# Chunk accumulation moved to a strided reduce with a carry slot in the row buffers, and the start-up work of the vector and scalar engines re-interleaved

A Trainium2 kernel in raw Bass, reviewed for correctness before it was run.

## The reference

~~~python
import numpy as np
import jax
import jax.numpy as jnp
def _softmax(x, axis=-1):
    return jax.nn.softmax(x, axis=axis)
def _gelu(x):
    return jax.nn.gelu(x, approximate=True)
def _silu(x):
    return jax.nn.silu(x)
def _sigmoid(x):
    return jax.nn.sigmoid(x)
def _layernorm(x, axis=-1, eps=1e-05):
    m = jnp.mean(x, axis=axis, keepdims=True)
    v = jnp.var(x, axis=axis, keepdims=True)
    return (x - m) / jnp.sqrt(v + eps)
def _scatter_add(tgt, idx, src, axis=0):
    return tgt.at[idx].add(src)
def _segment_sum(src, seg, n):
    return jax.ops.segment_sum(src, seg, n)
kernel_name = 'mk_rec_standalone_d1_rec_r8_a6f00c'
def setup_inputs(seed: int=0):
    np.random.seed(seed)
    _w = jnp.asarray
    def _rec_inputs():
        import jax
        import jax.numpy as jnp
        _rk = jax.random.key(seed)
        r_sequence_ids = jax.random.randint(jax.random.fold_in(_rk, 1), (1024, 200), 35, 109962, jnp.int32)
        return r_sequence_ids
    r_sequence_ids = _rec_inputs()
    def _L0_rec_setup():
        import jax, jax.numpy as jnp
        import numpy as np
        N_ITEMS = 12500
        HIDDEN = 512
        BATCH = 64
        SEQ = 200
        key = jax.random.key(seed)
        k1, k2, k3 = jax.random.split(key, 3)
        sequence_ids = jax.random.randint(k1, (BATCH, SEQ), 0, 13750, dtype=jnp.int64 if jax.config.jax_enable_x64 else jnp.int32)
        emb_table = jax.random.normal(k2, (N_ITEMS, HIDDEN), dtype=jnp.float32) * 0.02
        proj_w = jax.random.normal(k3, (HIDDEN, N_ITEMS), dtype=jnp.float32) * 0.02
        proj_b = jnp.zeros((N_ITEMS,), dtype=jnp.float32)
        return {'sequence_ids': sequence_ids, 'emb_table': emb_table, 'proj_w': proj_w, 'proj_b': proj_b}
    _L0_rec_all = _L0_rec_setup()
    _L0_rec_in = {k: v for k, v in _L0_rec_all.items() if k in ('emb_table', 'proj_w', 'proj_b')}
    del _L0_rec_all
    return {'r_sequence_ids': r_sequence_ids, 'L0_rec_emb_table': _L0_rec_in['emb_table'], 'L0_rec_proj_w': _L0_rec_in['proj_w'], 'L0_rec_proj_b': _L0_rec_in['proj_b']}
def reference(r_sequence_ids, L0_rec_emb_table, L0_rec_proj_w, L0_rec_proj_b):
    import jax
    import jax.numpy as jnp
    def _L0_rec_ref(sequence_ids, emb_table, proj_w, proj_b):
        import jax, jax.numpy as jnp
        import numpy as np
        N_ITEMS = 12500
        HIDDEN = 512
        BATCH = 64
        SEQ = 200
        valid = sequence_ids < emb_table.shape[0]
        safe_ids = jnp.where(valid, sequence_ids, 0)
        seq_emb = emb_table[safe_ids]
        seq_emb = seq_emb * valid[..., None].astype(seq_emb.dtype)
        denom = jnp.maximum(valid.sum(axis=1, keepdims=True).astype(seq_emb.dtype), 1.0)
        user_repr = seq_emb.sum(axis=1) / denom
        logits = user_repr @ proj_w + proj_b
        return logits
    y = _L0_rec_ref(r_sequence_ids, L0_rec_emb_table, L0_rec_proj_w, L0_rec_proj_b)
    return y
_drawn_inputs = setup_inputs
def setup_inputs(seed=0):
    import zlib
    import numpy as np
    out = dict(_drawn_inputs(seed))
    spreads = {'L0_rec_proj_b': (0.0, 0.1)}
    factors = {'L0_rec_emb_table': 2.918, 'L0_rec_proj_w': 2.914}
    for name, (base, spread) in spreads.items():
        noise = np.random.default_rng([zlib.crc32(name.encode()), seed]).standard_normal(out[name].shape)
        drawn = base * np.exp(spread * noise) if base else spread * noise
        out[name] = jnp.asarray(drawn.astype(out[name].dtype))
    for name, factor in factors.items():
        out[name] = (out[name] * factor).astype(out[name].dtype)
    return out
~~~

## The kernel before

This version passed the check below.

~~~python
import concourse.bass as bass
from concourse import mybir
from contextlib import ExitStack
def mean_embedding_projection(nc, ids, table, proj, bias, out, FAST=36,
                              JOIN=(0, 6, 11, 16, 21, 26, 31, 36)):
    F32, F32R, BF16 = mybir.dt.float32, mybir.dt.float32r, mybir.dt.bfloat16
    I32, U32 = mybir.dt.int32, mybir.dt.uint32
    ALU, ACT, AX = mybir.AluOpType, mybir.ActivationFunctionType, mybir.AxisListType
    P = 128
    USERS, SEQ = ids.shape
    ITEMS, HID = table.shape
    TILES = USERS // P
    K = HID // P
    TOP = 8
    BW = 500
    NB = ITEMS // BW
    CH = 4
    BACK = 2
    TURNS = TOP // BACK
    LISTED = -(-FAST // TOP) * TOP
    PARTS = FAST // CH
    CHUNKS = PARTS * TILES
    BLOCKS = JOIN[-1] + NB
    RAW, SPLIT, BIAS, STAGE, ROWS, LISTS = 2, 4, 3, 2, 4, 2
    POOL_TILES = 4
    BANKS = 6
    LEAD_W = 5
    LEAD_BIAS = 2
    PART_AT = (0, 32, 64)
    BIAS_ROWS = PART_AT[-1] + NB
    LEAD_LOW = SPLIT - 1
    MORE = -(-(SEQ - FAST) // TOP)
    AGAIN = LISTED - FAST
    KEY_OPS = 4
    SORT_OPS = KEY_OPS + 2 * (LISTED // TOP)
    assert NB <= PART_AT[1] and BIAS_ROWS <= P
    assert CH == 4 and PARTS >= 3 and NB * BW == ITEMS and PARTS * CH == FAST and TOP % CH == 0 and PARTS * POOL_TILES % ROWS == 0
    assert len(JOIN) == TILES and JOIN[0] == 0 and TILES % POOL_TILES == 0 and POOL_TILES % LISTS == 0
    def tiles(q):
        here = [t for t in range(TILES) if JOIN[t] <= q < JOIN[t] + NB]
        return here[0], len(here)
    def after_block(q):
        return sum(tiles(x)[1] for x in range(q + 1))
    most_tiles = max(tiles(q)[1] for q in range(BLOCKS))
    def due(q):
        def step(c):
            t, j = divmod(c, PARTS)
            return max(0, JOIN[t - 1] - 2 - (j + 1) * (JOIN[t - 1] - JOIN[t]) // PARTS)
        return [c for c in range(PARTS, CHUNKS) if step(c) == q]
    assert sorted(sum(map(due, range(BLOCKS)), [])) == list(range(PARTS, CHUNKS))
    def gathered(c):
        return CH * (c // ROWS + 1)
    w_view = proj.rearrange("(k p) n -> p k n", p=P)
    out_view = out.rearrange("(m p) n -> p m n", p=P)
    ids_view = ids.rearrange("(m p) s -> p m s", p=P)
    bias_view = bias.rearrange("(b n) -> b n", n=BW)
    ctx = ExitStack()
    with ctx:
        def sb(name, shape, dt):
            return ctx.enter_context(nc.sbuf_tensor(name, shape, dt))
        def sem(name):
            return ctx.enter_context(nc.semaphore(name))
        ids_sb = sb("ids_sb", [P, TILES, SEQ], I32)
        shift = sb("shift", [P, SEQ], F32)
        key = sb("key", [P, SEQ], F32)
        top = sb("top", [P, LISTED], F32)
        index = sb("index", [P, LISTS, LISTED], U32)
        count = sb("count", [P, TILES], F32)
        count1 = sb("count1", [P, TILES], F32)
        inv_count = sb("inv_count", [P, TILES], F32)
        limit = sb("limit", [P, MORE], I32)
        over = sb("over", [P, TILES, MORE], F32)
        ones = sb("ones", [P, 1], F32)
        zero = sb("zero", [P, 1], F32)
        hit = sb("hit", [1, TILES, MORE], F32)
        rounds_f = sb("rounds_f", [1, 2 * TILES], F32)
        need = sb("need", [1, 2 * TILES], I32)
        rows = sb("rows", [P, ROWS, CH, HID], F32)
        sums = sb("sums", [P, CH, HID], F32)
        total = sb("total", [P, HID], F32)
        mean = sb("mean", [P, HID], F32)
        ident = sb("ident", [P, P], F32)
        mean_hi = sb("mean_hi", [P, TILES, K * P], F32R)
        mean_lo = sb("mean_lo", [P, TILES, K * P], F32R)
        fb_key = sb("fb_key", [P, SEQ + AGAIN], F32)
        fb_top = sb("fb_top", [P, TOP], F32)
        fb_index = sb("fb_index", [P, TOP], U32)
        fb_rows = sb("fb_rows", [P, BACK + 1, HID], F32)
        w_raw = sb("w_raw", [P, RAW, K, BW], F32)
        w_hi = sb("w_hi", [P, SPLIT, K, BW], F32R)
        w_lo = sb("w_lo", [P, SPLIT, K, BW], F32R)
        bias_raw = sb("bias_raw", [BIAS_ROWS, BW], F32)
        bias_parts = sb("bias_parts", [BIAS_ROWS, BW], BF16)
        pick = sb("pick", [BIAS_ROWS, NB], BF16)
        bias_sb = sb("bias_sb", [P, BIAS, BW], F32)
        stage = sb("stage", [P, STAGE, most_tiles, BW], F32)
        valid = stage[:, 0].rearrange("p m n -> p (m n)")[:, 0:TILES * SEQ].rearrange("p (t s) -> p t s", t=TILES)
        acc = ctx.enter_context(nc.psum_tensor("acc", [P, BANKS, 512], F32))
        turned = ctx.enter_context(nc.psum_tensor("turned", [P, K * P], F32))
        overs = turned[0:1]
        spread = ctx.enter_context(nc.psum_tensor("spread", [P, 512], F32))
        s_ids0 = sem("first_ids_loaded")
        s_ids = sem("ids_loaded")
        s_const = sem("constants_set")
        s_ident = sem("identity_built")
        s_sort = sem("sort_steps")
        s_index = sem("index_ready")
        s_count = sem("count_steps")
        s_overs = sem("overs_summed")
        s_need = sem("needs_ready")
        s_zeroed = sem("chunks_zeroed")
        s_rows = [sem(f"rows_gathered{i}") for i in range(ROWS)]
        s_summed = sem("chunks_summed")
        s_folded = sem("sums_folded")
        s_mean = sem("means_ready")
        s_turned = sem("means_turned")
        s_mean_hi = sem("mean_hi_ready")
        s_mean_lo = sem("mean_lo_ready")
        s_fb = [sem(f"branch_steps{t}") for t in range(TILES)]
        s_fb_go = sem("branch_index_ready")
        s_fb_rows = sem("branch_rows_gathered")
        s_pool_passed = sem("pool_passed")
        s_dve_passed = sem("dve_passed")
        s_raw = [sem(f"w_loaded{i}") for i in range(RAW)]
        s_bias_zero = sem("bias_rows_zeroed")
        s_bias_raw = sem("bias_loaded")
        s_bias_hi = sem("bias_high_ready")
        s_bias_parts = sem("bias_split_steps")
        s_pick = sem("pick_steps")
        s_spread = sem("bias_spread")
        s_bias = sem("bias_ready")
        s_w_hi = sem("w_hi_ready")
        s_w_lo = sem("w_lo_ready")
        s_product = sem("products_done")
        s_moved = sem("banks_freed")
        s_stored = [sem(f"stored{i}") for i in range(STAGE)]
        block = ctx.enter_context(nc.Block())
        def further(engine, t):
            return (engine.value_load(need[0:1, bass.ds(t + TILES, 1)], min_val=0, max_val=MORE),
                    engine.value_load(need[0:1, bass.ds(t, 1)], min_val=0, max_val=MORE * TILES))
        @block.sync
        def _(sp):
            def load_w(q):
                if q >= RAW:
                    sp.wait_ge(s_w_lo, q - RAW + 1)
                sp.dma_start(w_raw[:, q % RAW], w_view[:, :, bass.ts(q % NB, BW)]).then_inc(s_raw[q % RAW], 16)
            sp.dma_start(ids_sb[:, 0], ids_view[:, 0]).then_inc(s_ids0, 16)
            sp.dma_start(ids_sb[:, 1:], ids_view[:, 1:]).then_inc(s_ids, 16)
            sp.wait_ge(s_bias_zero, 1)
            for at in PART_AT:
                sp.dma_start(bias_raw[at:at + NB], bias_view).then_inc(s_bias_raw, 16)
            for q in range(LEAD_W):
                load_w(q)
            for q in range(BLOCKS):
                if q + LEAD_W < BLOCKS:
                    load_w(q + LEAD_W)
                first, n = tiles(q)
                sp.wait_ge(s_moved, BANKS + after_block(q))
                sp.dma_start(out_view[:, first:first + n, bass.ts(q % NB, BW)],
                             stage[:, q % STAGE, 0:n]).then_inc(s_stored[q % STAGE], 16)
            for i in range(STAGE):
                sp.wait_ge(s_stored[i], 16 * len(range(i, BLOCKS, STAGE)))
        @block.gpsimd
        def _(pool):
            def alone():
                pool.sem_inc(s_pool_passed, 1)
            pool.memset(ident[:], 0.0).then_inc(s_ident, 1)
            pool.wait_ge(s_ident, 1)
            pool.affine_select(out=ident[:], in_=ident[:], compare_op=ALU.not_equal, fill=1.0, base=0,
                               pattern=[[-1, P]], channel_multiplier=1).then_inc(s_ident, 1)
            pool.iota(limit[:], pattern=[[TOP, MORE]], base=FAST, channel_multiplier=0).then_inc(s_ident, 1)
            def gather(dst, column):
                return pool.indirect_dma_start(
                    out=dst, out_offset=None, in_=table,
                    in_offset=bass.IndirectOffsetOnAxis(ap=column, axis=0),
                    bounds_check=ITEMS - 1, oob_is_err=False)
            with pool.Fori(0, TILES // POOL_TILES) as i:
                for tt in range(POOL_TILES):
                    t = POOL_TILES * i + tt
                    for j in range(PARTS):
                        buf = (PARTS * tt + j) % ROWS
                        if CH * j % TOP == 0:
                            pool.wait_ge(s_index, LISTED // TOP * t + (CH * j // TOP + 1))
                        pool.wait_ge(s_zeroed, PARTS * t + (j + 1))
                        alone()
                        for c in range(CH):
                            gather(rows[:, buf, c, :], index[:, tt % LISTS, CH * j + c:CH * j + c + 1]).then_inc(
                                s_rows[buf], 16)
                    pool.wait_ge(s_need, 1)
                    rounds, rounds_before = further(pool, t)
                    with pool.If(rounds > 0):
                        with pool.Fori(0, rounds) as r:
                            for turn in range(TURNS):
                                pool.wait_ge(s_fb_go, TURNS * (rounds_before + r) + (turn + 1))
                                alone()
                                for c in range(BACK):
                                    gather(fb_rows[:, c, :], fb_index[:, BACK * turn + c:BACK * turn + c + 1]).then_inc(
                                        s_fb_rows, 16)
        @block.scalar
        def _(act):
            def clear(c):
                if c >= ROWS:
                    act.wait_ge(s_summed, c - ROWS + 1)
                nc.scalar.activation(rows[:, c % ROWS].rearrange("p c d -> p (c d)"),
                                     zero[:, 0:1].to_broadcast([P, CH * HID]), ACT.Copy).then_inc(s_zeroed, 1)
            def w_high(q):
                if q >= SPLIT:
                    act.wait_ge(s_product, after_block(q - SPLIT))
                act.wait_ge(s_raw[q % RAW], 16 * (q // RAW + 1))
                nc.scalar.activation(w_hi[:, q % SPLIT], w_raw[:, q % RAW], ACT.Copy).then_inc(s_w_hi, 1)
            def mean_high(t):
                act.wait_ge(s_turned, t + 1)
                nc.scalar.activation(mean_hi[:, t], turned[:], ACT.Copy).then_inc(s_mean_hi, 1)
            def bias_copy(q):
                act.wait_ge(s_spread, q + 1)
                if q >= BIAS:
                    act.wait_ge(s_moved, BANKS + after_block(q - BIAS))
                nc.scalar.activation(bias_sb[:, q % BIAS], spread[:, 0:BW], ACT.Copy).then_inc(s_bias, 1)
            act.wait_ge(s_const, 1)
            for c in range(ROWS):
                clear(c)
            act.wait_ge(s_bias_raw, 16 * len(PART_AT))
            nc.scalar.activation(bias_parts[:], bias_raw[:], ACT.Copy).then_inc(s_bias_hi, 1)
            for q in range(RAW):
                w_high(q)
            for c in range(PARTS):
                clear(c + ROWS)
                if RAW <= c + 1 < SPLIT:
                    w_high(c + 1)
                if c < LEAD_BIAS:
                    bias_copy(c)
            mean_high(0)
            for q in range(BLOCKS):
                if q + LEAD_BIAS < BLOCKS:
                    bias_copy(q + LEAD_BIAS)
                for c in due(q):
                    if c + ROWS < CHUNKS:
                        clear(c + ROWS)
                if q + SPLIT < BLOCKS:
                    w_high(q + SPLIT)
                if q + 2 in JOIN:
                    mean_high(JOIN.index(q + 2))
        @block.vector
        def _(dve):
            def alone():
                dve.sem_inc(s_dve_passed, 1)
            def keys(dst, t, step, at):
                dve.tensor_scalar(shift[:], ids_sb[:, t], 0.0, float(ITEMS), ALU.is_lt, ALU.mult).then_inc(step, 1)
                dve.wait_ge(step, at + 1)
                dve.tensor_tensor(dst, shift[:], ids_sb[:, t], ALU.add).then_inc(step, 1)
                dve.wait_ge(step, at + 2)
                dve.tensor_scalar(dst, dst, 0.0, -1.0, ALU.max, ALU.mult).then_inc(step, 1)
                dve.wait_ge(step, at + 3)
                dve.tensor_scalar(dst, dst, float(ITEMS), 0.0, ALU.add, ALU.max).then_inc(step, 1)
                dve.wait_ge(step, at + 4)
            def sort(t):
                at = SORT_OPS * t
                keys(key[:], t, s_sort, at)
                for r in range(LISTED // TOP):
                    eight = top[:, TOP * r:TOP * (r + 1)]
                    dve.max(eight, key[:]).then_inc(s_sort, 1)
                    dve.wait_ge(s_sort, at + KEY_OPS + 2 * r + 1)
                    dve.tensor_scalar(index[:, t % LISTS, TOP * r:TOP * (r + 1)], eight, -1.0, float(ITEMS),
                                      ALU.mult, ALU.add).then_inc(s_index, 1)
                    dve.match_replace(key[:], eight, key[:], -1.0).then_inc(s_sort, 1)
                    dve.wait_ge(s_sort, at + KEY_OPS + 2 * r + 2)
            def add_chunk(c):
                t, j = divmod(c, PARTS)
                if j == 0:
                    return
                if j == 1:
                    dve.wait_ge(s_rows[(c - 1) % ROWS], 16 * gathered(c - 1))
                else:
                    dve.wait_ge(s_summed, c)
                dve.wait_ge(s_rows[c % ROWS], 16 * gathered(c))
                dve.tensor_tensor(sums[:], rows[:, (c - 1) % ROWS] if j == 1 else sums[:], rows[:, c % ROWS],
                                  ALU.add).then_inc(s_summed, 2 if j == 1 else 1)
                if j == PARTS - 1:
                    half = CH // 2
                    dve.wait_ge(s_summed, c + 1)
                    dve.tensor_tensor(sums[:, 0:half], sums[:, 0:half], sums[:, half:], ALU.add).then_inc(s_folded, 1)
                    dve.wait_ge(s_folded, 2 * t + 1)
                    dve.tensor_tensor(total[:], sums[:, 0], sums[:, 1], ALU.add).then_inc(s_folded, 1)
            def mean_of(t):
                dve.wait_ge(s_folded, 2 * (t + 1))
                rounds, rounds_before = further(dve, t)
                with dve.If(rounds > 0):
                    keys(fb_key[:, 0:SEQ], t, s_fb[t], 0)
                    at = KEY_OPS
                    for r in range(LISTED // TOP):
                        dve.max(fb_top[:], fb_key[:, 0:SEQ]).then_inc(s_fb[t], 1)
                        dve.wait_ge(s_fb[t], at + 2 * r + 1)
                        dve.match_replace(fb_key[:, 0:SEQ], fb_top[:], fb_key[:, 0:SEQ], -1.0).then_inc(s_fb[t], 1)
                        dve.wait_ge(s_fb[t], at + 2 * r + 2)
                    at += 2 * (LISTED // TOP) + 1
                    dve.tensor_copy(fb_key[:, SEQ:], fb_top[:, TOP - AGAIN:]).then_inc(s_fb[t], 1)
                    dve.wait_ge(s_fb[t], at)
                    per_round = 2 * TURNS + 2
                    with dve.Fori(0, rounds) as r:
                        step = per_round * r + at
                        dve.max(fb_top[:], fb_key[:]).then_inc(s_fb[t], 1)
                        dve.wait_ge(s_fb[t], step + 1)
                        alone()
                        dve.match_replace(fb_key[:], fb_top[:], fb_key[:], -1.0).then_inc(s_fb[t], 1)
                        dve.tensor_scalar(fb_index[:], fb_top[:], -1.0, float(ITEMS), ALU.mult, ALU.add)
                        for turn in range(TURNS):
                            dve.memset(fb_rows[:, 0:BACK, :], 0.0).then_inc(s_fb_go, 1)
                            done = TURNS * (rounds_before + r) + (turn + 1)
                            dve.wait_ge(s_fb_rows, 16 * BACK * done)
                            dve.tensor_reduce(fb_rows[:, BACK, :],
                                              fb_rows[:, 0:BACK, :].rearrange("p c d -> p d c"),
                                              AX.X, ALU.add).then_inc(s_fb[t], 1)
                            dve.wait_ge(s_fb[t], step + (2 + 2 * turn + 1))
                            dve.tensor_tensor(total[:], total[:], fb_rows[:, BACK, :], ALU.add).then_inc(s_fb[t], 1)
                            dve.wait_ge(s_fb[t], step + (2 + 2 * turn + 2))
                            alone()
                dve.tensor_scalar(mean[:], total[:], inv_count[:, t:t + 1], None, ALU.mult).then_inc(s_mean, 1)
            def mean_low(t):
                dve.wait_ge(s_mean_hi, t + 1)
                dve.tensor_tensor(mean_lo[:, t], turned[:], mean_hi[:, t].bitcast(F32), ALU.subtract).then_inc(
                    s_mean_lo, 1)
            def w_low(q):
                dve.wait_ge(s_w_hi, q + 1)
                dve.tensor_tensor(w_lo[:, q % SPLIT], w_raw[:, q % RAW], w_hi[:, q % SPLIT].bitcast(F32),
                                  ALU.subtract).then_inc(s_w_lo, 1)
            def move_out(q):
                first, n = tiles(q)
                dve.wait_ge(s_bias, q + 1)
                if q >= STAGE:
                    dve.wait_ge(s_stored[q % STAGE], 16 * (q // STAGE))
                for r in range(after_block(q) - n, after_block(q)):
                    m = r - (after_block(q) - n)
                    dve.wait_ge(s_product, r + 1)
                    dve.tensor_tensor(stage[:, q % STAGE, m], acc[:, r % BANKS, 0:BW],
                                      bias_sb[:, q % BIAS], ALU.add).then_inc(s_moved, 1)
            dve.memset(zero[:], 0.0).then_inc(s_const, 1)
            dve.memset(bias_raw[:], 0.0).then_inc(s_bias_zero, 1)
            dve.memset(ones[:], 1.0).then_inc(s_moved, BANKS)
            dve.wait_ge(s_ids0, 16)
            sort(0)
            dve.wait_ge(s_ident, 2)
            low, lowest = (slice(at, at + NB) for at in PART_AT[1:])
            dve.tensor_tensor(pick[:], ident[0:BIAS_ROWS, 0:NB], ident[0:BIAS_ROWS, low], ALU.add).then_inc(s_pick, 1)
            dve.wait_ge(s_pick, 1)
            dve.tensor_tensor(pick[:], pick[:], ident[0:BIAS_ROWS, lowest], ALU.add).then_inc(s_pick, 1)
            dve.wait_ge(s_bias_hi, 1)
            dve.tensor_tensor(bias_parts[low], bias_raw[low], bias_parts[low], ALU.subtract)
            dve.tensor_tensor(bias_raw[lowest], bias_raw[lowest], bias_parts[lowest], ALU.subtract).then_inc(s_bias_parts, 1)
            dve.wait_ge(s_bias_parts, 1)
            dve.tensor_copy(bias_parts[lowest], bias_raw[lowest]).then_inc(s_bias_parts, 1)
            dve.wait_ge(s_bias_parts, 2)
            dve.tensor_tensor(bias_parts[lowest], bias_raw[lowest], bias_parts[lowest], ALU.subtract).then_inc(
                s_bias_parts, 1)
            dve.wait_ge(s_ids, 16)
            sort(1)
            dve.tensor_scalar(valid, ids_sb[:], float(ITEMS), None, ALU.is_lt).then_inc(s_count, 1)
            dve.wait_ge(s_count, 1)
            dve.tensor_reduce(count[:], valid, AX.X, ALU.add).then_inc(s_count, 1)
            dve.wait_ge(s_count, 2)
            dve.wait_ge(s_ident, 3)
            dve.tensor_tensor(over[:], count[:].rearrange("p (t o) -> p t o", o=1).to_broadcast([P, TILES, MORE]),
                              limit[:].rearrange("p (o r) -> p o r", o=1).to_broadcast([P, TILES, MORE]),
                              ALU.is_gt).then_inc(s_count, 1)
            dve.tensor_scalar(count1[:], count[:], 1.0, None, ALU.max).then_inc(s_count, 1)
            dve.wait_ge(s_count, 4)
            dve.reciprocal(inv_count[:], count1[:]).then_inc(s_count, 1)
            add_chunk(0)
            w_low(0)
            dve.wait_ge(s_count, 5)
            dve.wait_ge(s_overs, 1)
            dve.tensor_scalar(hit[:].rearrange("o t r -> o (t r)"), overs[0:1, 0:TILES * MORE], 1.0, None,
                              ALU.min).then_inc(s_count, 1)
            dve.wait_ge(s_count, 6)
            dve.memset(rounds_f[:, 0:1], 0.0)
            for t in range(1, TILES):
                dve.tensor_reduce(rounds_f[:, t:t + 1], hit[:, 0:t].rearrange("o t r -> o (t r)"), AX.X, ALU.add)
            dve.tensor_reduce(rounds_f[:, TILES:], hit[:], AX.X, ALU.add).then_inc(s_count, 1)
            dve.wait_ge(s_count, 7)
            dve.tensor_copy(need[:], rounds_f[:]).then_inc(s_need, 1)
            dve.wait_ge(s_need, 1)
            for c in range(1, PARTS):
                add_chunk(c)
                if c < LEAD_LOW:
                    w_low(c)
            mean_of(0)
            mean_low(0)
            for q in range(BLOCKS):
                for c in due(q):
                    add_chunk(c)
                    if c % PARTS == 0 and c // PARTS + 1 < TILES:
                        sort(c // PARTS + 1)
                if q + 2 in JOIN:
                    mean_of(JOIN.index(q + 2))
                if q + LEAD_LOW < BLOCKS:
                    w_low(q + LEAD_LOW)
                move_out(q)
                if q + 2 in JOIN:
                    mean_low(JOIN.index(q + 2))
        @block.tensor
        def _(pe):
            def turn(t):
                pe.wait_ge(s_mean, t + 1)
                if t:
                    pe.wait_ge(s_mean_lo, t)
                for k in range(K):
                    last = nc.tensor.transpose(turned[:, k * P:(k + 1) * P], mean[:, k * P:(k + 1) * P], ident[:])
                last.then_inc(s_turned, 1)
            def spread_bias(q, j):
                if q:
                    pe.wait_ge(s_bias, j + q)
                block = (j + q) % NB
                nc.tensor.matmul(spread[:, 0:BW], pick[:, bass.ds(block, 1)].to_broadcast([BIAS_ROWS, P]), bias_parts[:],
                                 start=True, stop=True).then_inc(s_spread, 1)
            def products(q, j):
                first, n = tiles(q)
                if q + LEAD_BIAS < BLOCKS:
                    spread_bias(q + LEAD_BIAS, j)
                pe.wait_ge(s_w_lo, j + (q + 1))
                buf = (j + q) % SPLIT
                for m in range(n):
                    r = j * n + (after_block(q) - n + m)
                    pe.wait_ge(s_moved, r + 1)
                    bank = acc[:, bass.ds(r % BANKS, 1), 0:BW].rearrange("p o n -> p (o n)")
                    for k in range(K):
                        hi, lo = (x[:, first + m, k * P:(k + 1) * P] for x in (mean_hi, mean_lo))
                        high, low = (x[:, bass.ds(buf, 1), k].rearrange("p o n -> p (o n)") for x in (w_hi, w_lo))
                        nc.tensor.matmul(bank, hi, high, start=k == 0, stop=False)
                        nc.tensor.matmul(bank, hi, low, start=False, stop=False)
                        last = nc.tensor.matmul(bank, lo, high, start=False, stop=k == K - 1)
                    last.then_inc(s_product, 1)
            pe.wait_ge(s_count, 3)
            pe.wait_ge(s_moved, BANKS)
            nc.tensor.matmul(overs[0:1, 0:TILES * MORE], ones[:], over[:].rearrange("p t r -> p (t r)"),
                             start=True, stop=True).then_inc(s_overs, 1)
            pe.wait_ge(s_pick, 2)
            pe.wait_ge(s_bias_parts, 3)
            for q in range(LEAD_BIAS):
                spread_bias(q, 0)
            pe.wait_ge(s_ident, 2)
            turn(0)
            q = 0
            while q < BLOCKS:
                first, n = tiles(q)
                pe.wait_ge(s_mean_lo, first + n)
                if q + 1 in JOIN:
                    turn(JOIN.index(q + 1))
                run = 1
                while q + run < BLOCKS and tiles(q + run) == (first, n) and q + run + 1 not in JOIN \
                        and q + run != BLOCKS - LEAD_BIAS:
                    run += 1
                if run > 1:
                    with pe.Fori(0, run) as j:
                        products(q, j)
                else:
                    products(q, 0)
                q += run
_INS = ["r_sequence_ids", "L0_rec_emb_table", "L0_rec_proj_w", "L0_rec_proj_b"]
def kernel(**inputs):
    import numpy as _np
    import concourse.bacc as _bacc
    from concourse import mybir as _mybir
    from concourse.bass_utils import run_bass_kernel_spmd as _run
    nc = _bacc.Bacc("TRN2", target_bir_lowering=False, num_devices=1)
    arrays, args = {}, []
    for name in _INS:
        a = _np.ascontiguousarray(inputs[name])
        arrays[f"in_{name}_dram"] = a
        args.append(nc.dram_tensor(f"in_{name}_dram", a.shape, _mybir.dt.from_np(a.dtype), kind="ExternalInput").ap())
    shape = (arrays["in_r_sequence_ids_dram"].shape[0], arrays["in_L0_rec_proj_w_dram"].shape[1])
    args.append(nc.dram_tensor("out_0_dram", shape, _mybir.dt.float32, kind="ExternalOutput").ap())
    mean_embedding_projection(nc, *args)
    r = _run(nc, [arrays], core_ids=[0])
    return r.results[0]["out_0_dram"]
~~~

## The change

Each gathered chunk of four embedding rows is now summed by one `tensor_reduce` that also folds in the running sum. That running sum travels in an extra slot 0 of the next row buffer and ends in `total`, so the separate accumulator, its fold steps and `s_folded` go away. The start-up is rearranged so that the first chunks are summed as soon as they arrive, with counting, the second sort and the branch counts placed between chunks, and the first weight splits and the bias copies placed there by `HIGH_AFTER`, `LOW_AFTER` and `BIAS_AFTER`.

~~~diff
--- before.py
+++ after.py
@@ -28,14 +28,15 @@
     LEAD_BIAS = 2
     PART_AT = (0, 32, 64)
     BIAS_ROWS = PART_AT[-1] + NB
     LEAD_LOW = SPLIT - 1
+    HIGH_AFTER, LOW_AFTER, BIAS_AFTER = (5, 7), (4, 5, 7), (2, 3)
     MORE = -(-(SEQ - FAST) // TOP)
     AGAIN = LISTED - FAST
     KEY_OPS = 4
     SORT_OPS = KEY_OPS + 2 * (LISTED // TOP)
     assert NB <= PART_AT[1] and BIAS_ROWS <= P
-    assert CH == 4 and PARTS >= 3 and NB * BW == ITEMS and PARTS * CH == FAST and TOP % CH == 0 and PARTS * POOL_TILES % ROWS == 0
+    assert NB * BW == ITEMS and PARTS * CH == FAST and TOP % CH == 0 and PARTS * POOL_TILES % ROWS == 0
     assert len(JOIN) == TILES and JOIN[0] == 0 and TILES % POOL_TILES == 0 and POOL_TILES % LISTS == 0
     def tiles(q):
         here = [t for t in range(TILES) if JOIN[t] <= q < JOIN[t] + NB]
         return here[0], len(here)
@@ -72,12 +73,11 @@
         over = sb("over", [P, TILES, MORE], F32)
         ones = sb("ones", [P, 1], F32)
         zero = sb("zero", [P, 1], F32)
         hit = sb("hit", [1, TILES, MORE], F32)
-        rounds_f = sb("rounds_f", [1, 2 * TILES], F32)
+        sums = sb("sums", [1, 2 * TILES], F32)
         need = sb("need", [1, 2 * TILES], I32)
-        rows = sb("rows", [P, ROWS, CH, HID], F32)
-        sums = sb("sums", [P, CH, HID], F32)
+        rows = sb("rows", [P, ROWS, CH + 1, HID], F32)
         total = sb("total", [P, HID], F32)
         mean = sb("mean", [P, HID], F32)
         ident = sb("ident", [P, P], F32)
         mean_hi = sb("mean_hi", [P, TILES, K * P], F32R)
@@ -110,9 +110,8 @@
         s_need = sem("needs_ready")
         s_zeroed = sem("chunks_zeroed")
         s_rows = [sem(f"rows_gathered{i}") for i in range(ROWS)]
         s_summed = sem("chunks_summed")
-        s_folded = sem("sums_folded")
         s_mean = sem("means_ready")
         s_turned = sem("means_turned")
         s_mean_hi = sem("mean_hi_ready")
         s_mean_lo = sem("mean_lo_ready")
@@ -183,9 +182,9 @@
                             pool.wait_ge(s_index, LISTED // TOP * t + (CH * j // TOP + 1))
                         pool.wait_ge(s_zeroed, PARTS * t + (j + 1))
                         alone()
                         for c in range(CH):
-                            gather(rows[:, buf, c, :], index[:, tt % LISTS, CH * j + c:CH * j + c + 1]).then_inc(
+                            gather(rows[:, buf, 1 + c, :], index[:, tt % LISTS, CH * j + c:CH * j + c + 1]).then_inc(
                                 s_rows[buf], 16)
                     pool.wait_ge(s_need, 1)
                     rounds, rounds_before = further(pool, t)
                     with pool.If(rounds > 0):
@@ -200,9 +199,9 @@
         def _(act):
             def clear(c):
                 if c >= ROWS:
                     act.wait_ge(s_summed, c - ROWS + 1)
-                nc.scalar.activation(rows[:, c % ROWS].rearrange("p c d -> p (c d)"),
+                nc.scalar.activation(rows[:, c % ROWS, 1:, :].rearrange("p c d -> p (c d)"),
                                      zero[:, 0:1].to_broadcast([P, CH * HID]), ACT.Copy).then_inc(s_zeroed, 1)
             def w_high(q):
                 if q >= SPLIT:
                     act.wait_ge(s_product, after_block(q - SPLIT))
@@ -224,12 +223,12 @@
             for q in range(RAW):
                 w_high(q)
             for c in range(PARTS):
                 clear(c + ROWS)
-                if RAW <= c + 1 < SPLIT:
-                    w_high(c + 1)
-                if c < LEAD_BIAS:
-                    bias_copy(c)
+                if c in BIAS_AFTER:
+                    bias_copy(BIAS_AFTER.index(c))
+                if c in HIGH_AFTER:
+                    w_high(RAW + HIGH_AFTER.index(c))
             mean_high(0)
             for q in range(BLOCKS):
                 if q + LEAD_BIAS < BLOCKS:
                     bias_copy(q + LEAD_BIAS)
@@ -264,26 +263,18 @@
                                       ALU.mult, ALU.add).then_inc(s_index, 1)
                     dve.match_replace(key[:], eight, key[:], -1.0).then_inc(s_sort, 1)
                     dve.wait_ge(s_sort, at + KEY_OPS + 2 * r + 2)
             def add_chunk(c):
-                t, j = divmod(c, PARTS)
-                if j == 0:
-                    return
-                if j == 1:
-                    dve.wait_ge(s_rows[(c - 1) % ROWS], 16 * gathered(c - 1))
-                else:
+                j = c % PARTS
+                if j:
                     dve.wait_ge(s_summed, c)
                 dve.wait_ge(s_rows[c % ROWS], 16 * gathered(c))
-                dve.tensor_tensor(sums[:], rows[:, (c - 1) % ROWS] if j == 1 else sums[:], rows[:, c % ROWS],
-                                  ALU.add).then_inc(s_summed, 2 if j == 1 else 1)
-                if j == PARTS - 1:
-                    half = CH // 2
-                    dve.wait_ge(s_summed, c + 1)
-                    dve.tensor_tensor(sums[:, 0:half], sums[:, 0:half], sums[:, half:], ALU.add).then_inc(s_folded, 1)
-                    dve.wait_ge(s_folded, 2 * t + 1)
-                    dve.tensor_tensor(total[:], sums[:, 0], sums[:, 1], ALU.add).then_inc(s_folded, 1)
+                start = 0 if j else 1
+                dst = rows[:, (c + 1) % ROWS, 0, :] if j < PARTS - 1 else total[:]
+                dve.tensor_reduce(dst, rows[:, c % ROWS, start:, :].rearrange("p c d -> p d c"), AX.X,
+                                  ALU.add).then_inc(s_summed, 1)
             def mean_of(t):
-                dve.wait_ge(s_folded, 2 * (t + 1))
+                dve.wait_ge(s_summed, PARTS * (t + 1))
                 rounds, rounds_before = further(dve, t)
                 with dve.If(rounds > 0):
                     keys(fb_key[:, 0:SEQ], t, s_fb[t], 0)
                     at = KEY_OPS
@@ -350,39 +341,40 @@
             dve.tensor_copy(bias_parts[lowest], bias_raw[lowest]).then_inc(s_bias_parts, 1)
             dve.wait_ge(s_bias_parts, 2)
             dve.tensor_tensor(bias_parts[lowest], bias_raw[lowest], bias_parts[lowest], ALU.subtract).then_inc(
                 s_bias_parts, 1)
-            dve.wait_ge(s_ids, 16)
-            sort(1)
-            dve.tensor_scalar(valid, ids_sb[:], float(ITEMS), None, ALU.is_lt).then_inc(s_count, 1)
-            dve.wait_ge(s_count, 1)
-            dve.tensor_reduce(count[:], valid, AX.X, ALU.add).then_inc(s_count, 1)
-            dve.wait_ge(s_count, 2)
-            dve.wait_ge(s_ident, 3)
-            dve.tensor_tensor(over[:], count[:].rearrange("p (t o) -> p t o", o=1).to_broadcast([P, TILES, MORE]),
-                              limit[:].rearrange("p (o r) -> p o r", o=1).to_broadcast([P, TILES, MORE]),
-                              ALU.is_gt).then_inc(s_count, 1)
-            dve.tensor_scalar(count1[:], count[:], 1.0, None, ALU.max).then_inc(s_count, 1)
-            dve.wait_ge(s_count, 4)
-            dve.reciprocal(inv_count[:], count1[:]).then_inc(s_count, 1)
-            add_chunk(0)
-            w_low(0)
-            dve.wait_ge(s_count, 5)
-            dve.wait_ge(s_overs, 1)
-            dve.tensor_scalar(hit[:].rearrange("o t r -> o (t r)"), overs[0:1, 0:TILES * MORE], 1.0, None,
-                              ALU.min).then_inc(s_count, 1)
-            dve.wait_ge(s_count, 6)
-            dve.memset(rounds_f[:, 0:1], 0.0)
-            for t in range(1, TILES):
-                dve.tensor_reduce(rounds_f[:, t:t + 1], hit[:, 0:t].rearrange("o t r -> o (t r)"), AX.X, ALU.add)
-            dve.tensor_reduce(rounds_f[:, TILES:], hit[:], AX.X, ALU.add).then_inc(s_count, 1)
-            dve.wait_ge(s_count, 7)
-            dve.tensor_copy(need[:], rounds_f[:]).then_inc(s_need, 1)
-            dve.wait_ge(s_need, 1)
-            for c in range(1, PARTS):
+            for c in range(PARTS):
                 add_chunk(c)
-                if c < LEAD_LOW:
-                    w_low(c)
+                if c == 1:
+                    dve.wait_ge(s_ids, 16)
+                    dve.tensor_scalar(valid, ids_sb[:], float(ITEMS), None, ALU.is_lt).then_inc(s_count, 1)
+                    dve.wait_ge(s_count, 1)
+                    dve.tensor_reduce(count[:], valid, AX.X, ALU.add).then_inc(s_count, 1)
+                    dve.wait_ge(s_count, 2)
+                    dve.wait_ge(s_ident, 3)
+                    dve.tensor_tensor(over[:], count[:].rearrange("p (t o) -> p t o", o=1).to_broadcast([P, TILES, MORE]),
+                                      limit[:].rearrange("p (o r) -> p o r", o=1).to_broadcast([P, TILES, MORE]),
+                                      ALU.is_gt).then_inc(s_count, 1)
+                    dve.tensor_scalar(count1[:], count[:], 1.0, None, ALU.max).then_inc(s_count, 1)
+                    dve.wait_ge(s_count, 4)
+                    dve.reciprocal(inv_count[:], count1[:]).then_inc(s_count, 1)
+                if c == 2:
+                    sort(1)
+                if c == 3:
+                    dve.wait_ge(s_count, 5)
+                    dve.wait_ge(s_overs, 1)
+                    dve.tensor_scalar(hit[:].rearrange("o t r -> o (t r)"), overs[0:1, 0:TILES * MORE], 1.0, None,
+                                      ALU.min).then_inc(s_count, 1)
+                    dve.wait_ge(s_count, 6)
+                    dve.memset(sums[:, 0:1], 0.0)
+                    for t in range(1, TILES):
+                        dve.tensor_reduce(sums[:, t:t + 1], hit[:, 0:t].rearrange("o t r -> o (t r)"), AX.X, ALU.add)
+                    dve.tensor_reduce(sums[:, TILES:], hit[:], AX.X, ALU.add).then_inc(s_count, 1)
+                    dve.wait_ge(s_count, 7)
+                    dve.tensor_copy(need[:], sums[:]).then_inc(s_need, 1)
+                    dve.wait_ge(s_need, 1)
+                if c in LOW_AFTER:
+                    w_low(LOW_AFTER.index(c))
             mean_of(0)
             mean_low(0)
             for q in range(BLOCKS):
                 for c in due(q):
~~~

## The check

The check is the build for the chip, then a run in the instruction-level simulator with its race detector on. The run must end, and the outputs must be finite and agree with the reference within bounds. The ways it can end:

A. it passes
B. a data race: two accesses to the same memory (SBUF, PSUM or DRAM) that nothing orders, a PSUM bank conflict among them
C. a semaphore race: a wait that different increments can meet, or an increment or clear that is not ordered with a wait and can change what the wait sees
D. deadlock or hang: instructions wait on each other for ever, whether the build finds the cycle, the simulator stops, or the run times out
E. NaN or inf turns up in an output or on the way
F. wrong values: finite, but they differ from the reference by more than the check allows
G. a read of memory that was never written or still holds another tile's data, or an access out of bounds
H. the build refuses the kernel: no space, an operand or instruction that the hardware rules do not allow, or a check of the builder such as low-precision accumulation
I. the chip stops the program with an error

## The review, before the run

Constants: PARTS=9, ROWS=4, CHUNKS=72, LISTED=40, RAW=2, SPLIT=4, LEAD_LOW=3, BLOCKS=61.

**Carry slot.** Chunk c reads `rows[:, c % ROWS, start:, :]` and writes `rows[:, (c + 1) % ROWS, 0, :]`.
- Read after write: chunk c+1 first waits `s_summed >= c+1`, which chunk c's own increment completes.
- Write after read: the latest possible reader of the target slot is chunk c-3. `s_summed >= c` covers it when j>0. For j=0, `mean_of` has already waited for `PARTS * (t + 1)`.
- Uninitialised read: chunks 0, 9, 18… use `start = 1`, so slot 0 is read only after it was written.
- Chunk 8 reads buffer 0, whose slot 0 chunk 7 wrote, and sends the result to `total`.

**Clears and gathers.** `clear` writes slots `1:` and the gathers write `1 + c`, so neither touches the carry. `clear(c)` waits `s_summed >= c-3`, which means chunk c-4 has been read. The old increment of 2 at j=1 is gone; each chunk now gives exactly one, so the threshold is exact. Pool then waits `s_zeroed >= c+1`. Its buffer `(PARTS * tt + j) % ROWS` equals c%4, because 36%4=0. `gathered(c)` still counts four gathers per visit.

**total.** It is written at c=9t+8. `mean_of(t)` waits `s_summed >= 9(t+1)` before reading it or adding fallback rows. The next write is chunk 9t+17. By then `mean_low(t)` has waited for `s_mean_hi`, which follows `s_turned` and `s_mean`, so the read is finished.

**Start-up deadlock (least trusted place).**
- ACT order: clear 4, 5, 6, bias 0, clear 7, bias 1, clear 8, 9, w_high 2, clear 10, 11, w_high 3, clear 12.
- DVE order: add 0, 1, counts, add 2, sort 1, add 3, need, add 4, w_low 0, add 5, w_low 1, add 6, 7, w_low 2, add 8.
- Adds 0–3 need only the first four clears.
- Bias 0 needs `s_spread`. PE reaches it after `s_count >= 3`, which comes after add 1, and after the earlier pick and bias splits. Clear 7 is therefore reachable.
- w_high 2 needs the load released by w_low 0, which follows add 4. ACT gets there after clear 9, which needs chunk 5.
- w_low 2, after add 7, needs w_high 2, which needs nothing later than add 5 and w_low 0.
- w_high 3 needs w_low 1. Clear 12 needs chunk 8, whose own clear 8 came earlier.
- Pool needs `s_need` only after tile 0's gathers, and DVE gives it after add 3. No cycle remains.

**Main loop.** `due(0)` is [9, 10, 11], and clears 9–12 are already issued. ACT then issues clears 13–15 as those chunks are summed. At most three chunks fall in one step. Tile t's last chunk is due at JOIN[t]-2, just before `mean_of(t)`.

**Sort and index.** `sort(1)` at c=2 follows the `s_ids` wait at c=1 and fills an unused list. Later sorts follow `add_chunk(9t)`, when the overwritten list's gathers have finished. The `s_sort` offsets, 14 per sort, are unchanged.

**Counts and branch.** `s_count` keeps its order of 1 to 7. `inv_count` is ready before `mean_of(0)`. The smaller `sums` replaces `rounds_f` with the same shape and waits.

**PSUM.** `overs` shares the `turned` bank. DVE reads it at c=3, and `turn(0)` waits `s_mean >= 1`. `spread` alternates through `s_spread` and `s_bias`.

**Space and operands.** `rows` takes 4·5·512·4 = 40960 B per partition, equal to the old `rows` plus `sums`. The `p c d -> p d c` reduce has the same form as the fallback's. The cleared slice is contiguous.

**Lead counts.** w_high 0–3, w_low 0–2 and bias 0–1 are each issued once, and the main loop continues at 4, 3 and 2.

**Numerics.** Only the order of an fp32 sum of at most 36 rows changes.

Chances: A 93%, B 2%, C 1%, D 2%, E 0.3%, F 0.7%, G 0.5%, H 0.4%, I 0.1%.

Forecast: A.

## The result

The version passed the check.

## Which parts matter

Each of these was run through the same check:

- the change without its part at lines 114 to 114 (from `s_folded = sem("sums_folded")`) of the kernel before: passed the check
- the change without its part at lines 187 to 204 (from `gather(rows[:, buf, c, :], index[:, tt % LISTS, CH * j + c:CH * j + c `) of the kernel before: was refused by the build ("AssertionError: activation free size mismatch: AP[0] has 2560 elements per partition, AP[1] has 2048 elements per partition /   line 463, in kernel: mean_embedding_projection(nc, *args) /   line 198, in mean_embedding_projection: @block.scalar")

## Why

The whole version passed, with the race detector on. The reasons below come from reading the code. The slips are not run unless a run is named.

**Carry slot.** Except for the last chunk of a tile, which writes `total`, chunk c writes its sum to `rows[:, (c + 1) % ROWS, 0, :]`, and chunk c+1 reads that slot together with its four gathered rows. `dve.wait_ge(s_summed, c)` orders the two for every j above 0. The wait is needed although both run on one engine: the Trainium skill, "VectorE: DVE Perf Modes", says the drain between two Vector instructions does not make a read after a write safe.

The slot was last read by chunk c-3 at the latest, which that wait also covers. When j is 0 there is no such wait, but chunk 9t follows `mean_of(t-1)`, which waited for 9t. For tile 1, chunk 9 is due at block 0, after `mean_of(0)`. For later tiles the first chunk is due at JOIN[t-1]-1, one block after `mean_of(t-1)`.

**First chunk of a tile.** `start = 0 if j else 1` keeps slot 0 out of the sum. With 0 in both cases, chunk 0 would read buffer 0's slot 0, which chunk 3 is the first to write. Chunk 9 would add a stale partial sum left in buffer 1 by chunk 4.

**Clear and gather.** Both moved to slots 1 to 4: `rows[:, c % ROWS, 1:, :]` and `rows[:, buf, 1 + c, :]`. Neither touches the carry, so it needs no ordering with them.

The run without this part was refused with "activation free size mismatch". The old clear covers 5·512 = 2560 elements, and the zero operand has 2048. That run put the old gather line back too, but the build stopped at the clear. A gather left in slots 0 to 3 would overwrite the carry with nothing to order it; that case was never tried.

**Increments.** Each chunk now raises `s_summed` by exactly one. `clear(c)` waits for c-3, so chunk c-4 has been read before its slots are zeroed. Keeping the old increment of 2 at j equal to 1 would let a clear start one chunk too early in tile 0, and one more in each later tile.

**Start-up order.** Vector code order is add 4, `w_low(0)`, add 5, `w_low(1)`, add 6, add 7, `w_low(2)`, add 8. Scalar code order is clear 9, `w_high(2)`, clear 10, clear 11, `w_high(3)`, clear 12. `w_low(2)` waits for `w_high(2)`, which stands behind clear 9, which waits for `s_summed >= 6`, the increment of add 5. Add 5 comes before `w_low(2)`, so the chain ends. `w_high(2)` also waits for its weight load, which `w_low(0)` releases, and that stands earlier still.

With `LOW_AFTER = (2, 3, 4)` the Vector engine would stand at `w_low(2)` ahead of add 5, and the Scalar engine at clear 9 waiting for add 5: a deadlock. The bias copies are safe as well. The tensor engine needs `s_count >= 3` first, and the count block sits after add 1, ahead of add 7, whose clear is queued behind the first bias copy.

**Removed semaphore.** Leaving the `s_folded` declaration in place passed, so deleting it is only tidying.

**Not settled.** No run varied the three placement tuples, the `start` rule or the gather offset alone. No run shown reports whether the inputs take the fallback branch, which now starts from `total` under the new `s_summed` wait; the id range gives about 23 valid ids per user on average, against the 36 of the fast path.

## On a chip

No chip run is shown, so timing-dependent behaviour and speed on hardware stay open. The Trainium skill, "SBUF — State Buffer", describes 16-byte lines with a penalty for each access that crosses to a new one, and the new reduce walks `c` in steps of a whole 512-element row, so its cost is unmeasured. Its legality and values rest on the build and the simulator; the fallback's reduce has the same form in the code.

## The review in hindsight

The forecast of A was right. The deciding step was writing out the Vector and Scalar start-up orders side by side and following `w_low(2)` back through `w_high(2)` and clear 9 to add 5, which left no cycle. The carry-slot paragraph was also sound: it named chunk c-3 as the latest possible reader and checked `start = 1` for chunks 0, 9 and 18.

One step was thinner than it looks. For j equal to 0 the review says `mean_of` "has already waited for `PARTS * (t + 1)`". For chunk 9t the wait that counts is the previous tile's, which reaches 9t. The review gave the due block of a tile's last chunk but, apart from tile 1's chunk 9 in `due(0)`, not of its first, and the first is what puts chunk 9t after `mean_of(t-1)`. Evaluating `step` at j equal to 0 gives JOIN[t-1]-1 for tiles from 2 on and closes that gap.

## What to carry to other kernels

When a running sum moves into a slot of a rotating buffer, check at least these: who first writes the slot, who last read it, which wait orders each write with the reads before and after it, whether the refill and the clear stay off it, and whether the first chunk skips it. When work is reordered on in-order engines that wait on each other, list the order of every engine in the chain and follow each wait back to an increment that can be reached without it. Here a build error on operand sizes caught a clear of the wrong width, which says nothing of a clear of the right width at the wrong slots; the run shown here never got as far as testing the gather offset beside it, so that needs its own reading.
